# A change to a kernel

A Trainium2 kernel in raw Bass. Each change is traced through the code before it is run; then its result is given, and at the end why.

## The inputs

The reference program's inputs, by name, type and shape:

~~~text
x: float32 [64, 64, 1024]
cond_128: float32 [64, 128]
fside_S_0: float32 [64]
L0_cond_W0: float32 [128, 128]
L0_cond_b0: float32 [128]
L0_cond_W1: float32 [128, 128]
L0_cond_b1: float32 [128]
L0_cond_W2: float32 [128, 8]
L0_cond_b2: float32 [8]
L0_cond_weight: float32 [8, 64, 64, 1]
L0_cond_bias_k: float32 [8, 64]
L0_ffn_weight: float32 [1024, 1024]
L0_ffn_bias: float32 [1024]
L1_cond_weight: float32 [64, 16, 9]
L1_cond_c_weight: float32 [64, 128]
L1_ffn_W_q: int32 [1024, 1024]
L1_ffn_scale: float16 [1024, 8]
L1_ffn_zero: float16 [1024, 8]
L1_ffn_bias: float16 [1024]
~~~

## The kernel

This version passes the check below. Parts that the changes do not touch are left out, as marked.

~~~python
import concourse.bass as bass
from concourse import mybir
from contextlib import ExitStack
def adaln_ffn_kernel(nc, x, cond, fside, cw0, cb0, cw1, cb1, cw2, cb2, cwk, cbk,
                     f0w, f0b, convw, ctxw, f1q, f1s, f1z, f1b, out):
    fp32, bf16, fp16 = mybir.dt.float32, mybir.dt.bfloat16, mybir.dt.float16
    i32, i16 = mybir.dt.int32, mybir.dt.int16
    ALU, ACT, AX = mybir.AluOpType, mybir.ActivationFunctionType, mybir.AxisListType
    B, C, L = x.shape
    P = 128
    T = B * C // P
    NB = P // C
    K = cwk.shape[0]
    D = cond.shape[1]
    CG, TAPS = convw.shape[1], convw.shape[2]
    G = C // CG
    R8 = P // CG
    S = L // R8
    PAD = TAPS // 2
    KT = L // P
    NG = f1s.shape[1]
    H = 512
    BG = NB * G
    SW = S + 2
# ... lines 25 to 30 left out
    with ctx:
        def sb(name, shape, dt):
            return ctx.enter_context(nc.sbuf_tensor(name, shape, dt))
        def sem(name):
            return ctx.enter_context(nc.semaphore(name))
        split_d = nc.dram_tensor("split_rows", (2, P, R8 * SW * 2), fp16, kind="Internal").ap()
        Y = sb("Y", [P, T * L], fp32)
# ... lines 38 to 46 left out
        def slot(n, k=1):
            return Y[:, n * L:(n + k) * L]
        def slot_dyn(t):
            return Y[:, bass.ds(t * L, L)]
        def mix_src(m, par, b):
            return pair[m][par * C:(par + 1) * C, :].rearrange("p (c t b) -> p b t c", c=KC, t=T)[:, b]
        def mix_dst(m, par, b):
            o = b * C + (2 * m + par) * KC
            return mixw[b * C:(b + 1) * C, :, o:o + KC]
        def held(eng, value):
            return value if isinstance(value, int) else eng.snap(value)
        def w0c(r):
            return fixed[:, (r % 2) * H:(r % 2 + 1) * H].bitcast(bf16)
        def w1i(n):
            return (slot(16 + n) if n < 5 else work[:, (n * L):(n + 1) * L]).bitcast(i32)
        def w1c(n):
            at = (8 * L, 7 * L, W0_SLOT, W0_SLOT, W0_SLOT + 1, 8 * L, 5 * L, 6 * L)[n]
            words = slot(at)[:, n % 2 * H:(n % 2 + 1) * H] if 2 <= n < 5 else work[:, at:at + H]
            return words.bitcast(fp16)
        mixw = work[:, 0:T * P].rearrange("p (t m) -> p t m", t=T)
        KC = P // K
        KF = C * C // KC
        KR = K * KC
# ... lines 70 to 92 left out
        zs = small[:, 7 * P:8 * P]
        zero_of = lambda n: zs[:, n:KT * NG:KT]
        scale_of = lambda n: zs[:, KT * NG + n:2 * KT * NG:KT]
        zst = f0T[0:KT, 4:6, :].bitcast(fp16)
        expo = [work[:, n * H:(n + 1) * H].bitcast(bf16) for n in range(2)]
# ... lines 98 to 108 left out
        NS = 3 * TAPS
        NC = NS + 2
# ... lines 111 to 117 left out
        windowc = consts[:, 48:72].bitcast(fp16)
        tapcols = consts[:, 84:84 + 2 * NC]
        tapsum, tapsum2 = tapcols[:, 0:NS:3], tapcols[:, 1:NS:3]
        combT = work[0:NC, 8704:8704 + 2 * P]
        aggcol = consts[:, 144:144 + T]
        groups = [(0, 1), (1, 1), (2, 2)] + [g for r in range(1, R8) for g in ((3 * r + 1, 2), (3 * r + 3, 1))]
        groups += [(25, 2), (27, 2), (29, 1), (30, 1), (31, 1)]
        groups[-1:] = [(31, 0), (31, 1)]
        NGRP = len(groups)
        amax_t = stat[:, 0:NGRP]
        part_max, w_part = stat[:, 40:41], stat[:, 33:34]
        w_rows = stat[:, 20:20 + R8]
        x_inv, w_inv = stat[:, 36:37], stat[:, 37:38]
        x_mul, w_mul = stat[:, 38:39], stat[:, 39:40]
        acc_neg = stat[:, 42:43]
        x_wide = consts[:, 80:81]
        nmax, rsum, rinv = stat[0:B, 43:44], stat[0:B, 44:45], stat[0:B, 45:46]
        gelu_probe = stat[:, 41:42]
        w_all, x_all = stat[0:1, 46:47], stat[0:1, 47:48]
        ones = work[0:1, 8960:8960 + P]
        ident_b = small[:, 0:P].bitcast(bf16)
        ident_h = small[:, P:2 * P]
        pair = [ctx.enter_context(nc.psum_tensor(f"pair{n}", [P, 2 * H], fp32)) for n in range(4)]
        ps = [pair[n // 2][:, (n % 2) * H:(n % 2 + 1) * H] for n in range(8)]
        def turned_taps(q):
            return tapsf[:, q * H:(q + 1) * H].rearrange("p (r f a) -> p f r a", r=R8 // 2, a=CG)
        def taps_part(e, q):
            return taps16[:, e, :, :, 4 * q:4 * q + 4].rearrange("p h g r a -> p (h g) r a")
        ld = {n: sem("ld_" + n) for n in ("emb", "mw0", "mw1", "mw2", "ctw", "mbk", "wk", "fcol", "zs", "b0", "b1",
                                          "convw", "window")}
        ld_w0 = [sem(f"ld_w0_{n}") for n in range(R8)]
        ld_f1 = [sem(f"ld_f1_{n}") for n in range(KT)]
        ld_x = [sem(f"ld_x{n}") for n in range(T)]
        ones_made = sem("ones_made")
        ident_zero = sem("ident_zero")
        mixw_zero = sem("mixw_zero")
        taps_zero = sem("taps_zero")
        window_zero = sem("window_zero")
        windowp_ones = sem("windowp_ones")
        agg_done = sem("agg_done")
        qT_in = [sem(f"qT_in{n}") for n in range(2)]
        ident_made = sem("ident_made")
        ident_cast = sem("ident_cast")
        mlp_mm = sem("mlp_mm")
        mlp_ev = sem("mlp_ev")
        own_made = sem("own_made")
        idle_zero = sem("idle_zero")
        mbk_zero = sem("mbk_zero")
        taps_made = sem("taps_made")
        taps_mm = sem("taps_mm")
        taps_ev = sem("taps_ev")
        taps_split = sem("taps_split")
        mix_mm = sem("mix_mm")
        placed_act = sem("placed_act")
        placed_dve = sem("placed_dve")
        zs_mm = sem("zs_mm")
        zs_ev = sem("zs_ev")
        w1_less = sem("w1_less")
        first_v = sem("first_v")
        first_wide = sem("first_wide")
        first_bits = sem("first_bits")
        first_sum = sem("first_sum")
        first_q = sem("first_q")
        q_turned = sem("q_turned")
        w_red = sem("w_red")
        w_chain = sem("w_chain")
        w_pe = sem("w_pe")
        w_step = sem("w_step")
        w0v = sem("w0v")
        w0v_first = sem("w0v_first")
        w0q = sem("w0q")
        w1d = sem("w1d")
        wT_mm = sem("wT_mm")
        wT_ev = sem("wT_ev")
        mixed = sem("mixed")
        mixed_ev = sem("mixed_ev")
        mixed_red = sem("mixed_red")
        x_pe = sem("x_pe")
        x_step = sem("x_step")
        ctx_done = sem("ctx_done")
        tapsum_red = sem("tapsum_red")
        tapcols_made = sem("tapcols_made")
        tapsum_made = sem("tapsum_made")
        tapsum_mm = sem("tapsum_mm")
        window_parts = sem("window_parts")
        wsum_mm = sem("wsum_mm")
        fixed_ev = sem("fixed_ev")
        shifted_mm = sem("shifted_mm")
        shifted_ev = sem("shifted_ev")
        fixed_mm = sem("fixed_mm")
        b1_cast = sem("b1_cast")
        ld_x2 = [sem(f"ld_x2_{n}") for n in range(2)]
        pads = sem("pads")
        wide_done = sem("wide_done")
        v_done = sem("v_done")
        q_step = sem("q_step")
        q_done = sem("q_done")
        f0_done = sem("f0_done")
        x1_done = sem("x1_done")
        hi_done = sem("hi_done")
        lo_done = sem("lo_done")
        moved_sp = [sem(f"moved_sp{b}") for b in range(NB)]
        moved_pool = [sem(f"moved_pool{b}") for b in range(NB)]
        split_out = sem("split_out")
        split_in = sem("split_in")
        conv_done = sem("conv_done")
        yhi_done = sem("yhi_done")
        ylo_done = sem("ylo_done")
        seeded = sem("seeded")
        f1_done = sem("f1_done")
        res_done = sem("res_done")
        stored = sem("stored")
        turns0 = {3 * r + 7: r for r in range(R8)}
        turns1 = {3 * n + 8: n for n in range(KT - 2)}
        turn_order = []
        for t in range(T):
            if t in turns0:
                turn_order.append(("w0", turns0[t]))
            if t in turns1:
                turn_order.append(("w1", turns1[t]))
        turn_order += [("w1", KT - 2), ("w1", KT - 1)]
        def turn_at(kind, n):
            return turn_order.index((kind, n))
        def split_row(g):
            return split[g * CG:(g + 1) * CG].rearrange("p r s e -> p (r s e)")
        def conv_row(g):
            return convin[:, g].rearrange("p s e -> p (s e)")
        block = ctx.enter_context(nc.Block())
        @block.sync
        def _(sp):
            row = lambda a: a.rearrange("(a n) -> a n", a=1)
            f0_rows = f0w.rearrange("(r s) l -> s r l", r=R8)
            def load_mixing(t):
                sp.dma_start(slot(t), x_t[t]).then_inc(ld_x[t], 16)
            def load_w0(r):
                sp.dma_start(w0f[:, r, :], f0_rows[:, r, :]).then_inc(ld_w0[r], 16)
            def load_w1(n):
                sp.dma_start(w1i(n), f1q[n * P:(n + 1) * P, :]).then_inc(ld_f1[n], 16)
            sp.dma_start(emb, cond).then_inc(ld["emb"], 16)
            sp.dma_start(mw0, cw0).then_inc(ld["mw0"], 16)
            sp.dma_start(mb0, row(cb0)).then_inc(ld["mw0"], 16)
            for r in range(3):
                load_w0(r)
            load_w0(3)
            load_mixing(0)
# ... lines 263 to 272 left out
            for n in range(7):
# ... lines 274 to 280 left out
                if n in (1, 2):
                    r = slice((n - 1) * C, n * C)
                    sp.dma_start(ctw[r, :], ctxw).then_inc(ld["ctw"], 16)
                    sp.dma_start(fcol[r, :], fside.rearrange("(p a) -> p a", a=1)).then_inc(ld["fcol"], 16)
            load_mixing(15)
            for t in range(16, 21):
                sp.wait_ge(w1_less, t - 15)
                load_mixing(t)
            sp.wait_ge(wT_mm, turn_at("w1", 1) + 1)
# ... lines 290 to 301 left out
            def load_x(t, n):
                sp.dma_start(slot_dyn(t), x_t[t]).then_inc(ld_x2[n], 16)
            def store(t):
                sp.wait_ge(res_done, 2 * t + 2)
                sp.wait_ge(x_step, 4)
                sp.dma_start(out_t[t], slot_dyn(t)).then_inc(stored, 16)
            def turn_q(t, n):
                sp.wait_ge(q_done, t - 2)
                sp.wait_ge(x_step, 4)
                load_x(t, n)
                sp.dma_start_transpose(out=qT[n], in_=qn[n]).then_inc(qT_in[n], 16)
            def turn(t, n, conv_read):
                both, back = held(sp, 2 * t + 2), held(sp, 16 * t - 16)
                if conv_read is not None:
                    conv_read = held(sp, conv_read)
                sp.wait_ge(lo_done, both)
                sp.dma_start(split_d[n], split.rearrange("p r s e -> p (r s e)")).then_inc(split_out, 16)
                sp.wait_ge(split_out, back)
                if conv_read is not None:
                    sp.wait_ge(conv_done, conv_read)
                sp.dma_start(convin.rearrange("p g s e -> p g (s e)"),
                             split_d[n].rearrange("(g c) (r f) -> (c r) g f", g=BG, r=R8)).then_inc(split_in, 16)
# ... lines 324 to 326 left out
            def move(t):
                sp.wait_ge(lo_done, 2 * t + 2)
                for b in range(NB):
                    if t:
                        sp.wait_ge(conv_done, b + 1)
                    for g in (b * G, b * G + 1):
                        sp.dma_start(conv_row(g), split_row(g)).then_inc(moved_sp[b], 16)
            move(0)
            sp.wait_ge(first_q, 6)
            load_x(2, 0)
            move(1)
            sp.wait_ge(f0_done, 4)
            turn_q(3, 1)
            turn(2, 0, 4)
            sp.wait_ge(f0_done, 6)
            turn_q(4, 0)
            def phase2(t, n, more):
                store(t - 3)
                turn(t, n, 2 * t)
                if more:
                    turn_q(t + 2, n)
            with sp.Fori(3, T - 2 - 1, 2) as i:
                for n in range(2):
                    phase2(i + n, 1 - n, True)
            phase2(T - 3, 1, True)
            for n in range(2):
                phase2(T - 2 + n, n, False)
            store(T - 3)
            store(T - 2)
            for h in range(2):
                sp.wait_ge(res_done, 2 * T - 1 + h)
                sp.dma_start(out_t[T - 1, :, h * H:(h + 1) * H], slot(T - 1)[:, h * H:(h + 1) * H])\
                    .then_inc(stored, 16)
            sp.wait_ge(stored, 16 * (T + 1))
        @block.gpsimd
        def _(pool):
            nc.gpsimd.memset(ident[:, :], 0.0).then_inc(ident_zero, 1)
            nc.gpsimd.memset(ones, 1.0).then_inc(ones_made, 1)
            pool.wait_ge(ident_zero, 1)
            nc.gpsimd.affine_select(out=ident[:, :], in_=ident[:, :], compare_op=ALU.not_equal, fill=1.0, base=0,
                                    pattern=[[-1, P]], channel_multiplier=1).then_inc(ident_made, 1)
            wk_rows = cwk.rearrange("k (o c) i a -> o k c (i a)", c=KC)
            for o in range(C // KC):
                pool.dma_start(wkf[:, o * C:(o + 1) * C], wk_rows[o]).then_inc(ld["wk"], 16)
            for b in range(NB):
                pool.dma_start(convraw[b * C:(b + 1) * C], convw).then_inc(ld["convw"], 16)
            nc.gpsimd.memset(mbk2, 0.0).then_inc(mbk_zero, 1)
            nc.gpsimd.memset(wide_taps, 0.0).then_inc(taps_zero, 1)
            nc.gpsimd.memset(tapcols, 0.0).then_inc(tapcols_made, 1)
            pool.wait_ge(tapcols_made, 1)
            nc.gpsimd.memset(tapcols[:, NS:NC], 1.0).then_inc(tapcols_made, 1)
            nc.gpsimd.memset(tapcols[:, NC + 2:NC + 3], 1.0).then_inc(tapcols_made, 1)
            nc.gpsimd.memset(window, 0.0).then_inc(window_zero, 1)
            nc.gpsimd.memset(windowp[:, 2], 1.0).then_inc(windowp_ones, 1)
            pool.wait_ge(ld["convw"], 32)
            pool.wait_ge(taps_zero, 1)
            pool.wait_ge(windowp_ones, 1)
            for b in range(NB):
                r = slice(b * C, (b + 1) * C)
                if b:
                    pool.wait_ge(taps_made, 1)
                nc.gpsimd.tensor_copy(wide_taps[r, :, (1 - b) * 7:(1 - b) * 7 + R8], convraw[r, :, b:b + R8])\
                    .then_inc(taps_made, 1)
            pool.wait_ge(taps_made, 2)
            for r in range(R8):
                o = (r + 4) % R8
                ev = nc.gpsimd.tensor_copy(taps_rows[:, :, :, r], wide_taps[:, :, o:o + R8].rearrange("p c w -> p w c"))
            ev.then_inc(taps_made, 1)
            grp = lambda a: a.rearrange("p (g k) -> p g k", g=NG)
            wide = lambda a: a.unsqueeze(2).to_broadcast([P, NG, L // NG])
            def times_w1(n):
                pool.wait_ge(zs_ev, 1)
                pool.wait_ge(w1_less, n + 1)
                nc.gpsimd.tensor_tensor(grp(w1c(n)), grp(w1c(n)), wide(scale_of(n)), ALU.mult).then_inc(w1d, 1)
            def round_w0(r):
                if r >= 2:
                    pool.wait_ge(wT_mm, turn_at("w0", r - 2) + 1)
                pool.wait_ge(w_chain, 3 * r + 3)
                nc.gpsimd.tensor_tensor(w0c(r), w0f[:, r, :], wz[r % 2], ALU.subtract).then_inc(w0q, 1)
            for q in range(2):
                pool.wait_ge(taps_ev, 1)
                nc.gpsimd.tensor_copy(taps_part(0, q), turned_taps(q)).then_inc(taps_split, 1)
            for q in range(2):
                pool.wait_ge(taps_split, q + 1)
                nc.gpsimd.tensor_tensor(taps_part(1, q), turned_taps(q), taps_part(0, q), ALU.subtract)\
                    .then_inc(taps_split, 1)
            win_src = f0b.rearrange("(s r) -> s r", r=R8)
            for r in range(R8):
                round_w0(r)
                times_w1(r)
                if r == 0:
                    pool.wait_ge(window_zero, 1)
                    pool.dma_start(window[:, PAD:PAD + R8], win_src).then_inc(ld["window"], 16)
                    pool.dma_start(window[1:P, 0:PAD], win_src[0:P - 1, R8 - PAD:R8]).then_inc(ld["window"], 16)
                    pool.dma_start(window[0:P - 1, PAD + R8:], win_src[1:P, 0:PAD]).then_inc(ld["window"], 16)
            pool.wait_ge(ld["window"], 48)
            nc.gpsimd.tensor_copy(windowp[:, 0], window).then_inc(window_parts, 1)
            pool.wait_ge(window_parts, 1)
            nc.gpsimd.tensor_tensor(windowp[:, 1], window, windowp[:, 0], ALU.subtract).then_inc(window_parts, 1)
            row = lambda a: a.rearrange("(a n) -> a n", a=1)
            pool.wait_ge(w1_less, KT)
            pool.dma_start(b1_row, row(f1b)).then_inc(ld["b1"], 16)
            pool.wait_ge(w0q, R8)
            pool.wait_ge(wT_mm, turn_at("w0", R8 - 1) + 1)
            pool.wait_ge(ld["b1"], 16)
            nc.gpsimd.tensor_copy(b1_wide, b1_row).then_inc(b1_cast, 1)
            pool.wait_ge(wT_mm, 2 * KT)
            pool.dma_start(shifted[NS:NS + 1, :], row(f0b)).then_inc(ld["b0"], 16)
            pool.wait_ge(b1_cast, 1)
            pool.dma_start(shifted[NS + 1:NC, :], b1_wide).then_inc(ld["b0"], 16)
            nc.gpsimd.memset(split[:, 0:4, S:SW, :], 0.0).then_inc(pads, 1)
            nc.gpsimd.memset(split[:, 4:8, 0:1, :], 0.0).then_inc(pads, 1)
            nc.gpsimd.memset(split[:, 4:8, S + 1:SW, :], 0.0).then_inc(pads, 1)
            for t in range(2):
                pool.wait_ge(lo_done, 2 * t + 2)
                for b in range(NB):
                    if t:
                        pool.wait_ge(conv_done, b + 1)
                    for g in (b * G + 2, b * G + 3):
                        pool.dma_start(conv_row(g), split_row(g)).then_inc(moved_pool[b], 16)
        @block.scalar
        def _(act):
            row = lambda a: a.rearrange("(a n) -> a n", a=1)
            act.dma_start(mw1, cw1).then_inc(ld["mw1"], 16)
            act.dma_start(mb1, row(cb1)).then_inc(ld["mw1"], 16)
            act.wait_ge(ident_made, 1)
            nc.scalar.activation(gelu_probe, ident[:, 0:1], ACT.Gelu).then_inc(ident_cast, 1)
            act.wait_ge(mlp_mm, 1)
            nc.scalar.copy(embT, ps[0][:, 0:B]).then_inc(mlp_ev, 1)
            act.dma_start(mw2, cw2).then_inc(ld["mw2"], 16)
            act.dma_start(rowb, row(cb2)).then_inc(ld["mw2"], 16)
            act.wait_ge(mlp_mm, 2)
            nc.scalar.activation(h0T, ps[1][:, 0:B], ACT.Gelu).then_inc(mlp_ev, 1)
            act.wait_ge(mlp_mm, 3)
            nc.scalar.activation(h1T, ps[2][:, 0:B], ACT.Gelu).then_inc(mlp_ev, 1)
            act.wait_ge(mlp_ev, 4)
            nc.scalar.activation(ex, ps[3][0:B, 0:K], ACT.Exp, bias=nmax, accum_out=rsum).then_inc(mlp_ev, 1)
            nc.scalar.copy(ident_b, ident[:, :]).then_inc(ident_cast, 1)
            nc.scalar.copy(ident_h, ident[:, :]).then_inc(ident_cast, 1)
            act.wait_ge(mixw_zero, 4)
            for m in range(2):
                act.wait_ge(mix_mm, m + 1)
                for par in range(2 - m):
                    for b in range(NB):
                        ev = nc.scalar.copy(mix_dst(m, par, b), mix_src(m, par, b))
                ev.then_inc(placed_act, 1)
            cols = lambda a, r: a[r, 0:B].rearrange("p (t b) -> p b t", b=NB)
            act.wait_ge(mlp_mm, 6)
            for b in range(NB):
                r = slice(b * C, (b + 1) * C)
                nc.scalar.copy(aggcol[r, :], ps[6][r, 320:384].rearrange("p (t b) -> p b t", b=NB)[:, b])\
                    .then_inc(agg_done, 1)
            def keep_mixed(t):
                for h in range(2 if t == T - 1 else 1):
                    c = slice(h * H, (h + 1) * H) if t == T - 1 else slice(0, L)
                    act.wait_ge(mixed, t + 1 + h)
                    nc.scalar.activation(slot(t)[:, c], pair[t % 2][:, c], ACT.Identity, bias=aggcol[:, t:t + 1])\
                        .then_inc(mixed_ev, 1)
            def keep_turned(dst, dt, at):
                act.wait_ge(wT_mm, at + 1)
                pb = ps[4 + at % 2][:, :].bitcast(dt).rearrange("p (k q) -> p k q", k=KT)
                nc.scalar.copy(dst, pb).then_inc(wT_ev, 1)
            def keep_w0(r):
                keep_turned(f0T[:, :, r * P:(r + 1) * P], bf16, turn_at("w0", r))
            def keep_w1(n):
                keep_turned(f1T[:, :, n * P:(n + 1) * P], fp16, turn_at("w1", n))
            def scale_w0(r):
                if r >= 2:
                    act.wait_ge(w0q, r - 1)
                nc.scalar.activation(wz[r % 2], w0f[:, r, :], ACT.Copy, scale=w_mul).then_inc(w0v, 1)
            def scaled(t, n=None):
                if n is None:
                    act.wait_ge(first_q, 6)
                else:
                    act.wait_ge(q_done, t - 3)
                nc.scalar.activation(expo[1 if n is None else n], slot_dyn(t), ACT.Copy, scale=x_wide).then_inc(wide_done, 1)
                nc.scalar.activation(slot_dyn(t), slot_dyn(t), ACT.Copy, scale=x_mul).then_inc(v_done, 1)
            def first_scaled(t):
                for h in range(2):
                    c = slice(h * H, (h + 1) * H)
                    act.wait_ge(x_step, 2)
                    if t == 0:
                        act.wait_ge(first_wide, h + 1)
                    nc.scalar.activation(slot(t)[:, c], slot(t)[:, c], ACT.Copy, scale=x_mul).then_inc(first_v, 1)
            def keep_first_q(t, h):
                pb = ps[(6 if t == 2 else 4) + h][:, 0:H // 2].bitcast(bf16).rearrange("p (k m) -> p k m", k=KT // 2)
                act.wait_ge(q_turned, 2 * t + h + 1)
                if t == 2:
                    act.wait_ge(f0_done, 2)
                nc.scalar.copy(qT[t % 2][:, 4 * h:4 * h + 4, :], pb).then_inc(qT_in[t % 2], 8)
            def hi(t):
# ... lines 518 to 520 left out
                for h in range(2):
# ... lines 522 to 525 left out
                    elif h == 0:
                        act.wait_ge(split_out, 16 * t - 32)
                    r = slice(4 * h, 4 * h + 4)
                    nc.scalar.copy(split[:, r, h:h + S, 0], v[:, r, :]).then_inc(hi_done, 1)
            def yhi(t, n):
                for b in range(NB):
                    act.wait_ge(conv_done, 2 * t + b + 1)
                    nc.scalar.copy(y1s[n][:, 0, :, b * C:(b + 1) * C].rearrange("p r (g a) -> p g r a", g=G),
                                   ps[4 + b][:, :].rearrange("p (g r a) -> p g r a", g=G, r=R8)).then_inc(yhi_done, 1)
            def keep_sums(h):
                act.wait_ge(shifted_mm, h + 1)
                nc.scalar.copy(shifted[0:NS, h * H:(h + 1) * H], ps[h][0:NS, :]).then_inc(shifted_ev, 1)
            def keep_fixed(h):
                c = slice(h * H, (h + 1) * H)
                act.wait_ge(fixed_mm, h + 1)
                nc.scalar.copy(fixed[:, c], ps[2 + h][:, :]).then_inc(fixed_ev, 1)
                act.wait_ge(wsum_mm, h + 1)
                nc.scalar.copy(wsum[:, c], ps[6 + h][:, :]).then_inc(fixed_ev, 1)
# ... lines 544 to 547 left out
            for t in range(T):
# ... lines 549 to 563 left out
                if t == 14:
                    act.wait_ge(mlp_mm, 8)
                    act.wait_ge(ld["fcol"], 32)
                    for b in range(NB):
                        r = slice(b * C, (b + 1) * C)
                        nc.scalar.activation(ctxcol[r, :], cols(ps[6], r)[:, b], ACT.Identity, bias=fcol[r, :])\
                            .then_inc(ctx_done, 1)
# ... lines 571 to 594 left out
            def loop_step(t, n):
                scaled(t + 2, n)
                hi(t)
                yhi(t - 1, 1 - n)
# ... lines 599 to 608 left out
        def round_offset(dve, src, z, mul, step, n0):
            nc.vector.tensor_scalar(z.bitcast(i16), z.bitcast(i16), 0x7F80, 0x0040,
                                    ALU.bitwise_and, ALU.bitwise_or).then_inc(step, 1)
            dve.wait_ge(step, n0 + 1)
            nc.vector.tensor_scalar(z, z, 1.5 * 2.0 ** -6, FP8_STEP, ALU.max, ALU.mult).then_inc(step, 1)
            dve.wait_ge(step, n0 + 2)
            nc.vector.scalar_tensor_tensor(out=src, in0=src, scalar=mul, in1=z, op0=ALU.mult, op1=ALU.add)\
                .then_inc(step, 1)
        @block.vector
        def _(dve):
            def clear_mixw(n):
                nc.vector.memset(mixw[:, n * R8:(n + 1) * R8, :], 0.0).then_inc(mixw_zero, 1)
            nc.vector.memset(idle_rows, 0.0).then_inc(idle_zero, 1)
            clear_mixw(0)
            clear_mixw(1)
            dve.wait_ge(ident_made, 1)
            nc.vector.tensor_reduce(own_c, ident[0:KR, 0:KR].rearrange("p (k c) -> p c k", k=K), AX.X, ALU.add)\
                .then_inc(own_made, 1)
            clear_mixw(2)
            clear_mixw(3)
            dve.wait_ge(ld["convw"], 32)
            dve.wait_ge(tapcols_made, 3)
            for part in (tapsum, tapsum2):
                nc.vector.tensor_reduce(part, convraw.rearrange("p c k -> p k c"), AX.X, ALU.add)\
                    .then_inc(tapsum_red, 1)
            def largest_w0(r):
                dve.wait_ge(ld_w0[r], 16)
                nc.vector.tensor_reduce(w_rows[:, r:r + 1], w0f[:, r, :], AX.X, ALU.max,
                                        apply_absolute_value=True).then_inc(w_red, 1)
            dve.wait_ge(mlp_mm, 4)
            nc.vector.tensor_reduce(nmax, ps[3][0:B, 0:K], AX.X, ALU.max, negate=True).then_inc(mlp_ev, 1)
            dve.wait_ge(mlp_ev, 5)
            nc.vector.reciprocal(rinv, rsum).then_inc(mlp_ev, 1)
            dve.wait_ge(mlp_ev, 6)
            nc.vector.tensor_scalar(attR.rearrange("p (k c) -> p k c", k=K),
                                    ex.unsqueeze(2).to_broadcast([B, K, KC]), rinv, None, ALU.mult).then_inc(mlp_ev, 1)
            dve.wait_ge(mlp_mm, 5)
            dve.wait_ge(own_made, 1)
            for h in range(2):
                c = slice(h * KC // 2, (h + 1) * KC // 2)
                nc.vector.tensor_tensor(attM[:, c], ps[6][0:KR, 256:256 + B].unsqueeze(1).to_broadcast([KR, KC // 2, B]),
                                        own_c[:, c].unsqueeze(2).to_broadcast([KR, KC // 2, B]), ALU.mult)\
                    .then_inc(mlp_ev, 1)
            def scales(inv, mul, src, step):
                nc.vector.tensor_scalar(inv, src, 1e-12, 1.0 / FP8_MAX, ALU.max, ALU.mult).then_inc(step, 1)
                dve.wait_ge(step, 1)
                nc.vector.reciprocal(mul, inv).then_inc(step, 1)
                dve.wait_ge(step, 2)
            def place_last():
                dve.wait_ge(mixw_zero, 4)
                dve.wait_ge(mix_mm, 2)
                for b in range(NB):
                    ev = nc.vector.tensor_copy(mix_dst(1, 1, b), mix_src(1, 1, b))
                ev.then_inc(placed_dve, 1)
            def largest_mixed(n):
                t, k = groups[n]
                if t < T - 1:
                    dve.wait_ge(mixed_ev, t + k)
                    part = slot(t, k)
                else:
                    dve.wait_ge(mixed_ev, T + k)
                    part = slot(t)[:, k * H:(k + 1) * H]
                nc.vector.tensor_reduce(stat[:, n:n + 1], part, AX.X, ALU.max,
                                        apply_absolute_value=True).then_inc(mixed_red, 1)
            def less_w1(n):
                dve.wait_ge(zs_ev, 1)
                dve.wait_ge(ld_f1[n], 16)
                if 2 <= n < 5:
                    dve.wait_ge(w0q, n // 4 + 1)
                if n == 5:
                    dve.wait_ge(wT_mm, turn_at("w1", 0) + 1)
                if n >= 6:
                    dve.wait_ge(w1_less, n)
                grp = lambda a: a.rearrange("p (g k) -> p g k", g=NG)
                zero = zero_of(n).unsqueeze(2).to_broadcast([P, NG, L // NG])
                nc.vector.tensor_tensor(grp(w1c(n)), grp(w1i(n)), zero, ALU.subtract).then_inc(w1_less, 1)
            for r in range(3):
                largest_w0(r)
            place_last()
            largest_w0(3)
            for r in range(4, R8):
                largest_w0(r)
            dve.wait_ge(w_red, R8)
            nc.vector.tensor_reduce(w_part, w_rows, AX.X, ALU.max).then_inc(w_red, 1)
            largest_mixed(0)
            dve.wait_ge(w_pe, 1)
            nc.vector.tensor_reduce(w_all, ps[7][0:1, 0:P], AX.X, ALU.max).then_inc(w_red, 1)
            largest_mixed(1)
            dve.wait_ge(w_pe, 2)
            scales(w_inv, w_mul, ps[7][:, 128:129], w_step)
            nc.vector.tensor_scalar(wz[0], w0f[:, 0, :], w_mul, None, ALU.mult).then_inc(w0v_first, 1)
            dve.wait_ge(w0v_first, 1)
            for r in range(R8):
                if r:
                    dve.wait_ge(w0v, r)
                round_offset(dve, w0f[:, r, :], wz[r % 2], w_mul, w_chain, 3 * r)
                less_w1(r)
                if r:
                    largest_mixed(2 * r + 1)
                largest_mixed(2 * r + 2)
            for n in range(2 * R8 + 1, NGRP):
                largest_mixed(n)
            dve.wait_ge(mixed_red, NGRP)
            nc.vector.tensor_reduce(part_max, amax_t, AX.X, ALU.max).then_inc(mixed_red, 1)
            dve.wait_ge(x_pe, 1)
            nc.vector.tensor_reduce(x_all, ps[7][0:1, 0:P], AX.X, ALU.max).then_inc(mixed_red, 1)
            dve.wait_ge(x_pe, 2)
            scales(x_inv, x_mul, ps[7][:, 128:129], x_step)
            def first_widen(t):
                for h in range(2):
                    c = slice(h * H, (h + 1) * H)
                    if t == 2:
                        dve.wait_ge(first_q, 2)
                    if t == 0:
                        nc.vector.tensor_scalar(expo[0][:, c], slot(0)[:, c], x_mul, FP8_STEP, ALU.mult, ALU.mult)\
                            .then_inc(first_wide, 1)
                    else:
                        dve.wait_ge(first_v, 2 * t + h + 1)
                        nc.vector.tensor_scalar(expo[t % 2][:, c], slot(t)[:, c], FP8_STEP, None, ALU.mult)\
                            .then_inc(first_wide, 1)
                for h in range(2):
                    z = expo[t % 2][:, h * H:(h + 1) * H].bitcast(i16)
                    dve.wait_ge(first_wide, 2 * t + h + 1)
                    nc.vector.tensor_scalar(z, z, 0x7F80, 0x0040, ALU.bitwise_and, ALU.bitwise_or)\
                        .then_inc(first_bits, 1)
            def first_quantise(t):
                for h in range(2):
                    c = slice(h * H, (h + 1) * H)
                    z, v = expo[t % 2][:, c], slot(t)[:, c]
                    dve.wait_ge(first_bits, 2 * t + h + 1)
                    dve.wait_ge(first_v, 2 * t + h + 1)
                    nc.vector.scalar_tensor_tensor(out=v, in0=z, scalar=FP8_LEAST, in1=v, op0=ALU.max, op1=ALU.add)\
                        .then_inc(first_sum, 1)
                    if t == 2:
                        dve.wait_ge(q_turned, 2)
                    dve.wait_ge(first_sum, 2 * t + h + 1)
                    nc.vector.scalar_tensor_tensor(out=qn[t % 2][:, c], in0=z, scalar=FP8_LEAST, in1=v, op0=ALU.max,
                                                   op1=ALU.subtract).then_inc(first_q, 1)
            def offset(t, n):
                dve.wait_ge(wide_done, t - 2)
                z = expo[n].bitcast(i16)
                nc.vector.tensor_scalar(z, z, 0x7F80, 0x0040, ALU.bitwise_and, ALU.bitwise_or).then_inc(q_step, 1)
                dve.wait_ge(q_step, 2 * t - 5)
                dve.wait_ge(v_done, t - 2)
                nc.vector.scalar_tensor_tensor(out=slot_dyn(t), in0=expo[n], scalar=FP8_LEAST, in1=slot_dyn(t),
                                               op0=ALU.max, op1=ALU.add).then_inc(q_step, 1)
            def quantise(t, n, ge):
                dve.wait_ge(qT_in[n], ge)
                dve.wait_ge(q_step, 2 * t - 4)
                nc.vector.scalar_tensor_tensor(out=qn[n], in0=expo[n], scalar=FP8_LEAST, in1=slot_dyn(t), op0=ALU.max,
                                               op1=ALU.subtract).then_inc(q_done, 1)
            def residual0(t, n, ge):
                dve.wait_ge(ld_x2[n], ge)
                for h in range(2):
                    dve.wait_ge(f0_done, 2 * t + h + 1)
                    v = Y[:, bass.ds(t * L + h * H, H)]
                    nc.vector.scalar_tensor_tensor(out=v, in0=ps[h][:, :], scalar=acc_neg, in1=v, op0=ALU.mult,
                                                   op1=ALU.add).then_inc(x1_done, 1)
            def lo(t):
                v = slot_dyn(t).rearrange("p (s r) -> p r s", r=R8)
                for h in range(2):
                    dve.wait_ge(hi_done, 2 * t + h + 1)
                    r = slice(4 * h, 4 * h + 4)
                    s = slice(h, h + S)
                    nc.vector.tensor_tensor(split[:, r, s, 1], v[:, r, :], split[:, r, s, 0], ALU.subtract)\
                        .then_inc(lo_done, 1)
            def ylo(t, n):
                for b in range(NB):
                    dve.wait_ge(yhi_done, 2 * t + b + 1)
                    part = lambda e: y1s[n][:, e, :, b * C:(b + 1) * C].rearrange("p r (g a) -> p g r a", g=G)
                    nc.vector.tensor_tensor(part(1), ps[4 + b][:, :].rearrange("p (g r a) -> p g r a", g=G, r=R8),
                                            part(0), ALU.subtract).then_inc(ylo_done, 1)
            def residual1(t, h):
                dve.wait_ge(f1_done, 2 * t + h + 1)
                v = Y[:, bass.ds(t * L + h * H, H)]
                nc.vector.tensor_tensor(v, ps[2 + h][:, :], v, ALU.add).then_inc(res_done, 1)
            def seed(t, h, first=False):
                if not first:
                    dve.wait_ge(res_done, 2 * t - 1 + h)
                c = slice(h * H, (h + 1) * H)
                nc.vector.scalar_tensor_tensor(out=ps[2 + h][:, :], in0=wsum[:, c], scalar=ctxcol[:, bass.ds(t, 1)],
                                               in1=fixed[:, c], op0=ALU.mult, op1=ALU.add).then_inc(seeded, 1)
            first_widen(0)
            first_quantise(0)
            nc.vector.tensor_scalar(x_wide, x_mul, FP8_STEP, None, ALU.mult).then_inc(x_step, 1)
            nc.vector.tensor_scalar(acc_neg, x_inv, w_inv, -1.0, ALU.mult, ALU.mult).then_inc(x_step, 1)
            first_widen(1)
            first_quantise(1)
# ... lines 797 to 815 left out
            def step(t, n, ge, more=True):
                residual1(t - 3, 1)
                if more:
                    offset(t + 1, 1 - n)
                    quantise(t + 1, 1 - n, ge if n else ge - 16)
                seed(t - 2, 1)
                residual0(t, n, ge)
                lo(t)
                residual1(t - 2, 0)
                ylo(t - 1, 1 - n)
                seed(t - 1, 0)
# ... lines 827 to 842 left out
        def _(pe):
            mm = nc.tensor.matmul
            def keep_clock(n, cols=P):
                for _ in range(n):
                    mm(ps[7][:, 0:cols], idle_rows[:, 0:P], idle_rows[:, 0:cols], start=True, stop=True)
            pe.wait_ge(idle_zero, 1)
            keep_clock(5, H)
            pe.wait_ge(ident_made, 1)
            pe.wait_ge(ld["emb"], 16)
            nc.tensor.transpose(ps[0][:, 0:B], emb, ident[0:B, 0:B]).then_inc(mlp_mm, 1)
            pe.wait_ge(ld["mw0"], 32)
            pe.wait_ge(ones_made, 1)
            mm(ps[1][:, 0:B], mb0, ones[0:1, 0:B], start=True, stop=False)
            keep_clock(2)
            pe.wait_ge(mlp_ev, 1)
            mm(ps[1][:, 0:B], mw0, embT, start=False, stop=True).then_inc(mlp_mm, 1)
            pe.wait_ge(ld["mw1"], 32)
            mm(ps[2][:, 0:B], mb1, ones[0:1, 0:B], start=True, stop=False)
            pe.wait_ge(mlp_ev, 2)
            mm(ps[2][:, 0:B], mw1, h0T, start=False, stop=True).then_inc(mlp_mm, 1)
            pe.wait_ge(ld["mw2"], 32)
            mm(ps[3][0:B, 0:K], ones[0:1, 0:B], rowb, start=True, stop=False)
            pe.wait_ge(mlp_ev, 3)
            mm(ps[3][0:B, 0:K], h1T, mw2, start=False, stop=True).then_inc(mlp_mm, 1)
            keep_clock(16)
            pe.wait_ge(mlp_ev, 7)
            nc.tensor.transpose(ps[6][0:KR, 256:256 + B], attR, ident[0:B, 0:B]).then_inc(mlp_mm, 1)
            def turned_tap_rows(ws):
                pe.wait_ge(taps_made, 3)
                for w in ws:
                    last = nc.tensor.transpose(pair[2][:, w * P:(w + 1) * P],
                                               taps_rows[:, w].rearrange("p c r -> p (c r)"), ident[:, :])
                if w == R8 - 1:
                    last.then_inc(taps_mm, 1)
            keep_clock(8)
            pe.wait_ge(ld["wk"], 16 * (C // KC))
            for m in range(2):
                for h in range(2):
                    if m == 0:
                        pe.wait_ge(mlp_ev, 8 + h)
                    last = mm(ps[2 * m + h][:, :], wkf[:, m * 2 * C:(m + 1) * 2 * C],
                              attM[:, h * KC // 2:(h + 1) * KC // 2].rearrange("p c b -> p (c b)"),
                              start=True, stop=True)
                last.then_inc(mix_mm, 1)
            turned_tap_rows(range(R8))
            pe.wait_ge(ld["mbk"], 32)
            mm(ps[6][:, 320:384], mbk2, attM[:, 0, :], start=True, stop=True).then_inc(mlp_mm, 1)
            def mixed_tile(t):
                pe.wait_ge(ld_x[t], 16)
                if t >= 2:
                    pe.wait_ge(mixed_ev, t - 1)
                for h in range(2):
                    last = mm(ps[2 * (t % 2) + h][:, :], mixw[:, t, :], slot(t)[:, h * H:(h + 1) * H],
                              start=True, stop=True)
                    if h or t == T - 1:
                        last.then_inc(mixed, 1)
                    if t == 3 and h == 0:
                        pe.wait_ge(w_red, R8 + 2)
                        mm(ps[7][:, 128:129], ones, w_all, start=True, stop=True).then_inc(w_pe, 1)
            def turned(at, dt, src, idt):
                if at >= 2:
                    pe.wait_ge(wT_ev, at - 1)
                else:
                    pe.wait_ge(taps_ev, 1)
                pb = ps[4 + at % 2][:, :].bitcast(dt)
                for k in range(KT):
                    last = nc.tensor.transpose(pb[:, k * P:(k + 1) * P], src(k), idt)
                last.then_inc(wT_mm, 1)
            def turned0(r):
                pe.wait_ge(ident_cast, 3)
                pe.wait_ge(w0q, r + 1)
                turned(turn_at("w0", r), bf16, lambda k: w0c(r)[:, k * P:(k + 1) * P], ident_b)
            def turned1(n):
                pe.wait_ge(w1d, n + 1)
                turned(turn_at("w1", n), fp16, lambda k: w1c(n)[:, bass.ds(R8 - 1 - k, S, R8)], ident_h)
            pe.wait_ge(placed_act, 2)
            pe.wait_ge(placed_dve, 1)
            for t in range(T):
                mixed_tile(t)
                if t == 2:
                    pe.wait_ge(w_red, R8 + 1)
                    nc.tensor.transpose(ps[7][0:1, 0:P], w_part, ident[:, :]).then_inc(w_pe, 1)
                if t == 3:
                    pe.wait_ge(ident_cast, 3)
                    pe.wait_ge(agg_done, 2)
                    pe.wait_ge(ld["zs"], 32)
                    for z in range(2):
                        for g in range(NG):
                            o8 = (z * NG + g) * KT
                            last = nc.tensor.transpose(ps[6][:, 384:384 + P // 2].bitcast(fp16)[:, o8:o8 + KT],
                                                       zst[:, z, g::NG], ident_h[0:KT, 0:KT])
                    last.then_inc(zs_mm, 1)
                if t == 11:
                    pe.wait_ge(ld["ctw"], 32)
                    nc.tensor.transpose(ps[6][:, P:2 * P], ctw, ident[:, :]).then_inc(mlp_mm, 1)
                if t == 13:
                    pe.wait_ge(mlp_ev, 10)
                    mm(ps[6][:, 0:B], ctwT, embT, start=True, stop=True).then_inc(mlp_mm, 1)
                if t == 17:
                    pe.wait_ge(w_step, 2)
                    pe.wait_ge(tapsum_red, 2)
                    for k in range(2):
                        last = nc.tensor.transpose(ps[7][0:NC, H - (2 - k) * P:H - (1 - k) * P],
                                                   tapcols[:, k * NC:(k + 1) * NC], ident[:, :])
                    last.then_inc(tapsum_mm, 1)
                if t in turns0:
                    turned0(turns0[t])
                if t in turns1:
                    turned1(turns1[t])
            def turned_first_q(t, h):
                pb = ps[(6 if t == 2 else 4) + h][:, 0:H // 2].bitcast(bf16)
                pe.wait_ge(first_q, 2 * t + h + 1)
                if t == 1:
                    pe.wait_ge(qT_in[0], 8 * h + 8)
                if t == 2:
                    pe.wait_ge(fixed_ev, 2 * h + 2)
                for k in range(4):
                    at = (4 * h + k) * P
                    last = nc.tensor.transpose(pb[:, k * P:(k + 1) * P], qn[t % 2][:, at:at + P], ident_b)
                last.then_inc(q_turned, 1)
            def keep_clock_wide(n):
                for _ in range(n):
                    mm(ps[5][:, :], ident_b, f0T[:, 0, 0:H], start=True, stop=True)
            def first_ffn0(t, n, before):
                for kh in range(2):
                    pe.wait_ge(qT_in[n], before + 8 * kh + 8)
                    for h in range(2):
                        if kh == 0:
                            if t:
                                pe.wait_ge(x1_done, 2 * t - 1 + h)
                            else:
                                pe.wait_ge(shifted_ev, h + 1)
                        for k in range(4 * kh, 4 * kh + 4):
                            last = mm(ps[h][:, :], qT[n][:, k, :], f0T[:, k, h * H:(h + 1) * H],
                                      start=(k == 0), stop=(k == KT - 1))
                        if kh:
                            last.then_inc(f0_done, 1)
            def ffn0(t, n, ge):
                pe.wait_ge(qT_in[n], ge)
                for h in range(2):
                    pe.wait_ge(x1_done, 2 * t - 1 + h)
                    for k in range(KT):
                        last = mm(ps[h][:, :], qT[n][:, k, :], f0T[:, k, h * H:(h + 1) * H],
                                  start=(k == 0), stop=(k == KT - 1))
                    last.then_inc(f0_done, 1)
            def conv(t, first=False):
                if not (isinstance(t, int) and t < 2):
# ... lines 990 to 1003 left out
            def ffn1(t, n, h):
                pe.wait_ge(ylo_done, 2 * t + 2)
                pe.wait_ge(seeded, 2 * t + 1 + h)
                for e in range(2):
                    for k in range(KT):
                        last = mm(ps[2 + h][:, :], y1s[n][:, e, k, :], f1T[:, k, h * H:(h + 1) * H],
                                  start=False, stop=(e == 1 and k == KT - 1), skip_group_check=True)
                last.then_inc(f1_done, 1)
            def weight_sums(h, ks):
                c = slice(h * H, (h + 1) * H)
                for k in ks:
                    last = mm(ps[h][0:NS, :], windowc[:, 3 * (R8 - 1 - k):3 * (R8 - 1 - k) + NS], f1T[:, k, c],
                              start=(k == 0), stop=(k == KT - 1))
                if ks[-1] == KT - 1:
                    last.then_inc(shifted_mm, 1)
            def fixed_part(h):
                pe.wait_ge(shifted_ev, h + 1)
                mm(ps[2 + h][:, :], combT[:, 0:P], shifted[:, h * H:(h + 1) * H], start=True, stop=True)\
                    .then_inc(fixed_mm, 1)
            def wsum_part(h):
                mm(ps[6 + h][:, :], combT[:, P:2 * P], shifted[:, h * H:(h + 1) * H], start=True, stop=True)\
                    .then_inc(wsum_mm, 1)
# ... lines 1026 to 1060 left out
            def step(t, n, ge, first=False):
                if not first:
                    ffn0(t, n, ge)
                ffn1(t - 2, n, 0)
                conv(t - 1)
                ffn1(t - 2, n, 1)
# ... lines 1067 to 1076 left out
_INS = ['x', 'cond_128', 'fside_S_0', 'L0_cond_W0', 'L0_cond_b0', 'L0_cond_W1', 'L0_cond_b1', 'L0_cond_W2',
        'L0_cond_b2', 'L0_cond_weight', 'L0_cond_bias_k', 'L0_ffn_weight', 'L0_ffn_bias', 'L1_cond_weight',
        'L1_cond_c_weight', 'L1_ffn_W_q', 'L1_ffn_scale', 'L1_ffn_zero', 'L1_ffn_bias']
def kernel(**inputs):
# ... lines 1081 to 1086 left out
    for name in _INS:
        a = _np.ascontiguousarray(inputs[name])
        arrays[f"in_{name}_dram"] = a
        args.append(nc.dram_tensor(f"in_{name}_dram", a.shape, _mybir.dt.from_np(a.dtype), kind="ExternalInput").ap())
    out = nc.dram_tensor("out_dram", inputs['x'].shape, _mybir.dt.float32, kind="ExternalOutput").ap()
# ... lines 1092 to 1094 left out
~~~

## The check

Each version is built for the chip and then run in the instruction-level simulator with its race detector on. The run must end, and the outputs must be finite and agree with the reference within bounds. A version can fail by a data race, a semaphore race, a deadlock, NaN or inf, wrong values, a read of memory that it has not written, or a refusal by the build. The simulator fills memory that was never written with NaN and refuses most reads of bytes that still belong to an earlier tile. The race detector takes semaphore waits and drains, with what follows from them, as order. Queue order serves between TensorE's matmuls and transposes, except in the row-tile case below; on another engine it does not order a compute instruction's write after an earlier compute instruction's read, whatever the distance. It also counts as data races, when nothing orders them, two engines on one PSUM bank and 32-partition quadrant, reads included; two matmuls from different row tiles of one tiling mode into one bank and quadrant; and two Pool instructions in which different Q7 cores both read or both write the same 16 partitions, the cores being counted from each operand's start partition. A wait on an engine's compute instruction covers its earlier compute instructions. Most reads of SBUF or PSUM bytes last written under another tensor's name are refused, padding included.

## Change 1, to the kernel above

~~~diff
--- before.py
+++ after.py
@@ -397,7 +397,9 @@
             def times_w1(n):
                 pool.wait_ge(zs_ev, 1)
                 pool.wait_ge(w1_less, n + 1)
-                nc.gpsimd.tensor_tensor(grp(w1c(n)), grp(w1c(n)), wide(scale_of(n)), ALU.mult).then_inc(w1d, 1)
+                g = slice(0, NG - 1)
+                nc.gpsimd.tensor_tensor(grp(w1c(n))[:, g], grp(w1c(n))[:, g], wide(scale_of(n))[:, g], ALU.mult)\
+                    .then_inc(w1d, 1)
             def round_w0(r):
                 if r >= 2:
                     pool.wait_ge(wT_mm, turn_at("w0", r - 2) + 1)
@@ -682,6 +684,11 @@
                 grp = lambda a: a.rearrange("p (g k) -> p g k", g=NG)
                 zero = zero_of(n).unsqueeze(2).to_broadcast([P, NG, L // NG])
                 nc.vector.tensor_tensor(grp(w1c(n)), grp(w1i(n)), zero, ALU.subtract).then_inc(w1_less, 1)
+            def times_last(n):
+                dve.wait_ge(w1_less, n + 1)
+                at = w1c(n)[:, (NG - 1) * (L // NG):]
+                nc.vector.tensor_tensor(at, at, scale_of(n)[:, NG - 1:NG].to_broadcast([P, L // NG]), ALU.mult)\
+                    .then_inc(w1d, 1)
             for r in range(3):
                 largest_w0(r)
             place_last()
@@ -705,6 +712,7 @@
                 less_w1(r)
                 if r:
                     largest_mixed(2 * r + 1)
+                times_last(r)
                 largest_mixed(2 * r + 2)
             for n in range(2 * R8 + 1, NGRP):
                 largest_mixed(n)
@@ -913,7 +921,7 @@
                 pe.wait_ge(w0q, r + 1)
                 turned(turn_at("w0", r), bf16, lambda k: w0c(r)[:, k * P:(k + 1) * P], ident_b)
             def turned1(n):
-                pe.wait_ge(w1d, n + 1)
+                pe.wait_ge(w1d, 2 * n + 2)
                 turned(turn_at("w1", n), fp16, lambda k: w1c(n)[:, bass.ds(R8 - 1 - k, S, R8)], ident_h)
             pe.wait_ge(placed_act, 2)
             pe.wait_ge(placed_dve, 1)
~~~

### Trace

1. The hunks in order.
 - `times_w1(n)` on Pool now multiplies groups 0 to NG-2 of `w1c(n)` and increments `w1d` by 1.
 - New `times_last(n)` on Vector waits `w1_less >= n+1`, multiplies the last group of `w1c(n)` in place by column NG-1 of `scale_of(n)`, and increments `w1d` by 1.
 - The Vector loop over r calls `times_last(r)` between the two `largest_mixed` calls.
 - `turned1(n)` on TensorE waits `w1d >= 2n+2` instead of `n+1`.

2. Shapes. `grp(w1c(n))` is [P, NG, L/NG], so `[:, g]` keeps NG-1 groups. `w1c(n)` is H fp32 words viewed as fp16, which is 1024 elements. L = 1024 follows from `KT = 8`: `w1c` has eight entries, and `keep_mixed` splits L into two H. The tail from `(NG-1)*(L/NG)` has L/NG elements. `scale_of(n)` is `zs[:, KT*NG+n:2*KT*NG:KT]`, NG columns. `[:, NG-1:NG]` is [P,1], broadcast to [P, L/NG]. The two parts tile the row exactly.

3. Operand legality. Vector reads fp16 twice from SBUF, with all partitions starting at 0, so no quadrant mismatch arises. The Pool operation has the same form as before. The tail starts at an even byte offset, as fp16 needs.

4. Do the Pool and Vector products collide? They write disjoint bytes of `w1c(n)`. Both read `scale_of(n)`, written before `zs_ev`. Vector waited `zs_ev >= 1` in `less_w1`; Pool keeps its own wait. `less_w1(n)` wrote the whole of `w1c(n)`, and `times_last` waits `w1_less >= n+1`, which covers it.

5. Can `w1d` be met by different increments? Pool adds one for each n, Vector adds one for each n, and the TensorE wait is for 2n+2. For n = 0 the value 2 should mean Pool 0 and Vector 0. Could it be Vector 0 and Vector 1, or Pool 0 and Pool 1? Vector 1 follows `less_w1(1)` and `round_offset(1)`, which waits `w0v >= 1`.

6. `w0v` increments come from ScalarE `scale_w0(r)`. For r = 1 the printed code has no wait on Pool, since `if r >= 2: act.wait_ge(w0q, r - 1)`. The `w0v_first` multiply covers r = 0. So Vector's r = 1 pass waits for ScalarE alone. `less_w1(1)` waits `zs_ev` and `ld_f1[1]`; neither names Pool's `times_w1(0)`. `times_last(1)` waits `w1_less >= 2`, Vector's own.

7. Does anything else make Vector 1 follow Pool `times_w1(0)`? `largest_mixed(2)`, (3) and (4) wait on `mixed_ev`: group 2 is (2,2), group 3 is (3r+1 = 4, 2) and group 4 is (6,1). They come from ScalarE `keep_mixed`, fed by TensorE `mixed_tile`. TensorE's first `turned0(0)` is at t = 7 and `turned1(0)` at t = 8. `times_last(1)` comes after group 3, which needs `mixed_ev >= 6`, below tile 7. No link to Pool 0 appears there.

8. So with Pool slow in `times_w1(0)`, Vector can finish `times_last(0)` and `times_last(1)`, giving `w1d = 2` with Pool at 0. TensorE at t = 8 waits `turned0(0)` first: `w0q >= 1`, which is Pool's `round_w0(0)`, before `times_w1(0)`. That leaves `times_w1(0)` unordered. The wait `w1d >= 2` then passes while groups 0 to NG-2 of `w1c(0)` are being written.

9. Later n: `turned1(1)` waits `w1d >= 4`. Vector 2 needs `w0v >= 3` or so, with ScalarE `w0q >= 1`, and `less_w1(2)` needs `w0q >= 1`. Pool `round_w0(1)` comes after `times_w1(0)`, but `w0q >= 1` is satisfied by `round_w0(0)`. Vector can therefore run ahead again by a product or more.

10. The reverse order, Pool running ahead of Vector: Pool `times_w1(1)` waits `w1_less >= 2`, and `less_w1(1)` follows `times_last(0)` in the Vector queue. Queue issue is not completion on that engine, but the operations are spaced by waits. The gap from step 6 stands alone.

11. Deadlock? `times_last(r)` waits only on an earlier Vector instruction. Total `w1d` is 16, and the last wait is 2*7+2 = 16. All waits are reachable.

12. Values: each element is multiplied once by its own scale; the rounding form is unchanged.

13. The detector looks at order, not only at the observed timing. The wait for 2 can be met by Pool 0 + Vector 0 or by Vector 0 + Vector 1, two engines incrementing one semaphore with no order between them. The same lack of order leaves TensorE's read of `w1c(0)` unordered with Pool's write; which label comes first depends on the semaphore check. The semaphore race is the first to be met. Parts of ScalarE's `for t` loop are left out, but the printed waits on `w0v` do not name `w1d`. Forecast: failure as a semaphore race.

Verdict before the run: it fails with a semaphore race (chance of passing: 12 in 100).

### Result

The version failed with a semaphore race.

~~~text
SemaphoreRace: DVE (I-873) increments semaphore 200:w1d from 2 to 3 and is not ordered after PE (I-1546)'s wait for it >= 2, which can be met by Pool (I-359) (incremented it to 2) and also by this update: on hardware the wait may pass after either.
~~~

## Trying a fix

Step 8 of the trace found it: `turned1(0)` is PE (I-1546)'s wait for 2. Pool (I-359) raised `w1d` to 2 in this run, and DVE (I-873), here the third increment, may count instead. Each engine's products need their own count.

~~~diff
--- before.py
+++ after.py
@@ -188,4 +188,5 @@
         w0q = sem("w0q")
         w1d = sem("w1d")
+        w1_tail = sem("w1_tail")
         wT_mm = sem("wT_mm")
         wT_ev = sem("wT_ev")
@@ -689,5 +690,5 @@
                 at = w1c(n)[:, (NG - 1) * (L // NG):]
                 nc.vector.tensor_tensor(at, at, scale_of(n)[:, NG - 1:NG].to_broadcast([P, L // NG]), ALU.mult)\
-                    .then_inc(w1d, 1)
+                    .then_inc(w1_tail, 1)
             for r in range(3):
                 largest_w0(r)
@@ -922,5 +923,6 @@
                 turned(turn_at("w0", r), bf16, lambda k: w0c(r)[:, k * P:(k + 1) * P], ident_b)
             def turned1(n):
-                pe.wait_ge(w1d, 2 * n + 2)
+                pe.wait_ge(w1d, n + 1)
+                pe.wait_ge(w1_tail, n + 1)
                 turned(turn_at("w1", n), fp16, lambda k: w1c(n)[:, bass.ds(R8 - 1 - k, S, R8)], ident_h)
             pe.wait_ge(placed_act, 2)
~~~

Each count now has one incrementing engine, so `n + 1` on both semaphores means both parts of `w1c(n)` are scaled before the transposes. Later waits on `wT_mm` inherit both. One more semaphore is needed; with `w1d` at 200 and about 43 printed after it, it likely fits below 256. The remaining risk is a left-out line that reuses `w1c(n)` or the scales without following `times_last`, which is unlikely. Chance of passing: 90 in 100.

The patched version passed the check.

The pass confirms that separate Pool and Vector counts close the reported race, and that no second fault was behind it for the check to find; the patched version was not run on a chip. The patch cures the fault and adds no order beyond the need: the split of the product stays, at the price of one semaphore. That left-out lines reuse nothing too early was a guess; the pass agrees with it.

## Why change 1 failed

The deciding rule is the check's: an increment that can also meet a wait must be ordered after that wait, which is the half that the message names, or after the increments that the wait counted. Vector's second product was ordered after neither. In the passing kernel only Pool incremented `w1d`, one product after another, so a count of n+1 meant products 0 to n.

A chip would be harmed too (not run): the engines are ordered only by semaphores, so TensorE could transpose `w1c(0)` while Pool's groups are still unscaled.

The trace in hindsight. Steps 5 to 8 decided it, with the right cause. Step 9 is false in "Vector 2 needs `w0v >= 3` or so": the loop waits `dve.wait_ge(w0v, r)`, so r = 2 needs 2. Its conclusion does not depend on that. These counts hold: group 3 is (4, 2) with `mixed_ev >= 6`, `turned1(0)` is at t = 8, and the total is 8 + 8 = 16.

Step 6 rests partly on left-out lines, since the calls of `scale_w0` are not printed; the message settles that nothing there orders the pair. Step 13's choice of label before the data race was a guess, which the result confirms. The data hazard of steps 8 and 13 is absent from the patched version, where TensorE waits for both engines' products.

To carry over. When a change splits one engine's work across two and both increment the old semaphore, check at each wait whether one engine's later increment can stand in for one that the other engine still owes. Unless waits order the increments, a summed threshold that one engine's later increment can also meet does not say whose work is done.
